# A change to a kernel

A Trainium2 kernel in raw Bass. Each change is traced through the code before it is run; then its result is given, and at the end why.

## The inputs

From the reference program:

~~~python
kernel_name = 'mk_decoder_preln_d1_seqx_r4_a7e439'
~~~

The reference program's inputs, by name, type and shape:

~~~text
x: float32 [4, 512, 512]
itok_BxS_13_99985: int32 [4, 512]
ctx_2048: float32 [4, 512, 512]
L0_attn_Wqk: float32 [512, 512]
L0_attn_bqk: float32 [512]
L0_attn_Wv: float32 [512, 512]
L0_attn_bv: float32 [512]
L0_attn_Wu: float32 [512, 512]
L0_attn_bu: float32 [512]
L0_attn_Wo: float32 [512, 512]
L0_attn_bo: float32 [512]
L0_attn_ln_g: float32 [512]
L0_attn_ln_b: float32 [512]
L0_ffn_W_up: float32 [2048, 512]
L0_ffn_W_gate: float32 [2048, 512]
L0_ffn_W_down: float32 [512, 2048]
~~~

## The kernel

This version passes the check below. Parts that the changes do not touch are left out, as marked.

~~~python
from contextlib import ExitStack
import numpy as np
import concourse.bass as bass
from concourse import mybir
ALU = mybir.AluOpType
ACT = mybir.ActivationFunctionType
AX = mybir.AxisListType
F32 = mybir.dt.float32
F16 = mybir.dt.float16
BF16 = mybir.dt.bfloat16
I32 = mybir.dt.int32
P = 128
B, S, D = 4, 512, 512
FF = 2048
K = D // P
T = S // P
NT = B * T
HD = 32
E = 4
VOCAB = 25000
SLOTS = NT + E - 1
# ... lines 22 to 24 left out
LN_EPS = 1e-5
Q_EPS = 1e-8
PARTS = ((0, 0), (1, 0), (0, 1))
def decoder(nc, x, itok, ctx_w, Wqk, bqk, Wv, bv, Wu, bu, Wo, bo, ln_g, ln_b, W_up, W_gate, W_down, out):
    es = ExitStack()
    def sb(name, shape, dt=F32):
        return es.enter_context(nc.sbuf_tensor(name, shape, dt))
    def sem(name):
        return es.enter_context(nc.semaphore(name))
# ... lines 34 to 42 left out
    xs_dram = nc.dram_tensor("sorted_tokens", ((SLOTS + 1) * P, D), F32, kind="Internal").ap()
    ys_dram = nc.dram_tensor("sorted_outputs", (SLOTS * P, D), F32, kind="Internal").ap()
    xs_v = xs_dram.rearrange("(c p) d -> p c d", p=P)
    ys_v = ys_dram.rearrange("(c p) d -> p c d", p=P)
# ... lines 47 to 51 left out
    nrm = sb("nrm", [P, T, D])
    n2 = sb("n2", [P, T, D])
# ... lines 54 to 56 left out
    kvm = sb("kvm", [P, K, P])
# ... lines 58 to 62 left out
    ident = sb("ident", [P, P])
    ident_b = sb("ident_b", [P, P], BF16)
    ones = sb("ones", [P, P])
    tri = sb("tri", [P, P])
    halfs = sb("halfs", [P, T])
    st = [sb(f"st{i}", [P, T, 6]) for i in range(3)]
    mv = [sb(f"mv{i}", [P, T, 2]) for i in range(3)]
    ve = [sb(f"ve{i}", [P, T]) for i in range(3)]
    rs = [sb(f"rs{i}", [P, T]) for i in range(3)]
# ... lines 72 to 83 left out
    pos_now = sb("pos_now", [P, T], I32)
# ... lines 85 to 89 left out
    ge, member, before = rt[:, 0:E + 1], rt[:, E + 1:2 * E + 1], rt[:, 2 * E + 1:3 * E + 1]
    scan = region[:, 5, 1, 0:2 * E * NT].rearrange("p (i e c) -> p i e c", i=2, e=E)
    qT, kk, vv, uT, on = [region[:, i] for i in range(5)]
# ... lines 93 to 95 left out
    signs = w_att[:].rearrange("p a b c d -> p (a b c d)")[:, 0:6 * FF].bitcast(BF16).rearrange(
# ... lines 97 to 101 left out
    xs_slot = [n2[:, i] for i in range(3)]
    ys_slot = [n2[:, 3], a32[:, 0], a32[:, 1]]
# ... lines 104 to 106 left out
    hid = tA
    ps = [es.enter_context(nc.psum_tensor(f"bank{i}", [P, 512], F32)) for i in range(8)]
    acc, tr, kv_ps, o_ps, prep = ps[0:2], ps[2:4], ps[4], ps[5:7], ps[7]
# ... lines 110 to 118 stand in the diff
        q_mm q_exp q_clip q_elu tn_mm n_aff a_mul a_hi a_lo v_mm v_bias v_act wo_mm x1_done
        x2_stat x2_aggr x2_norm pos_copied tk_mm k_copy u_mm u_act kv_mm kv_evac o_mm o_copy o_stat o_aggr o_norm
        tx_mm xs_hi xs_lo z_mm z_act h_mul th_mm h_hi h_lo y_mm y_evac sign_a sign_b unit_mm unit_copy
        y_added x3_stat x3_aggr x3_norm t3_mm x3_hi x3_lo pos3_copied
        up_mm gate_mm up_act hid_mul hid_hi hid_lo down_mm out_made""".split()
    s = {n: sem(n) for n in names}
    def wait_apart(eng, name, value):
        if not isinstance(value, int):
            eng.lower_val(value)
        eng.wait_ge(s["zero_src"], 1)
        eng.wait_ge(s[name], value)
    block = es.enter_context(nc.Block())
    @block.sync
    def _(sp):
        for t in range(T):
            sp.dma_start(resid[:, t], x_v[:, t]).then_inc(s[f"x_first{t}"], 16)
        sp.dma_start(att_slot[0], att_v[0]).then_inc(s["att_in0"], 16)
        for i, v in enumerate((bqk, bu, ln_g, ln_b)):
            sp.dma_start(cols[:, i], column(v), allow_slow_non_contiguous=True).then_inc(s["cols_in"], 16)
        sp.dma_start(tok[:, :], tok_v, allow_slow_non_contiguous=True).then_inc(s["tok_in"], 16)
        for m in (1, 2, 3):
            sp.dma_start(att_slot[m], att_v[m]).then_inc(s[f"att_in{m}"], 16)
        sp.dma_start(bv_bc[:, :], bv.partition_broadcast(P)).then_inc(s["rows_in"], 16)
        sp.dma_start(bo_bc[:, :], bo.partition_broadcast(P)).then_inc(s["rows_in"], 16)
        sp.dma_start(resid[:, T:NT], x_v[:, T:NT]).then_inc(s["x_rest"], 16)
        def expert_weights(b):
            sp.dma_start(stage[:, 0], ctx_v[:, bass.ds(b, 1)].rearrange("p a r d -> p (a r) d")).then_inc(
# ... lines 146 to 149 left out
        def weights(b, first):
            if first:
                sp.wait_ge(s["w_lo"], 1)
                expert_weights(b)
                sp.wait_ge(s["w_lo"], 2)
                summed_unit(b, 0, 1)
                sp.wait_ge(s["zero_src"], 1)
                with sp.Fori(0, (SLOTS + 1) // 2) as i:
                    sp.dma_start(xs_v[:, bass.ds(2 * i, 2)], a32[:, :, :]).then_inc(s["zeroed"], 16)
            else:
                sp.wait_ge(s["abs_done"], 3 * b - 1)
                expert_weights(b)
                sp.wait_ge(s["abs_done"], 3 * b)
                summed_unit(b, 0, 1)
            sp.wait_ge(s["ctx_mm"], 4 * b + 4)
            summed_unit(b, 1, 0)
            sp.wait_ge(s["abs_done"], 3 * b + 1)
# ... lines 167 to 170 left out
        def unit(g, j):
            sp.dma_start(unit_slot[j], unit_v[j][:, bass.ds(g, 1)].rearrange("p a r d -> p (a r) d")).then_inc(
                s[f"unit_in{j}"], 16)
        def sorted_tile(i, slot):
            sp.dma_start(xs_slot[slot], xs_v[:, bass.ds(i, 1)].rearrange("p a d -> p (a d)")).then_inc(
                s[f"xs_in{slot}"], 16)
        sp.wait_ge(s["abs_done"], 3 * B - 1)
# ... lines 178 to 184 stand in the diff
            unit(1, j)
        sp.wait_ge(s["scattered"], 16 * NT)
        for i in range(3):
            sorted_tile(i, i)
        with sp.Fori(2, 4) as g:
            for j in range(3):
                sp.wait_ge(s["sign_b"], 3 * (g - 1) + j + 1)
                unit(g, j)
                sp.wait_ge(s["tx_mm"], 3 * (g - 2) + j + 1)
                sorted_tile(3 * (g - 1) + j, j)
        with sp.Fori(2, 5) as g:
            for j in range(3):
                sp.wait_ge(s["tx_mm"], 3 * g + j + 1)
                sorted_tile(3 * g + j + 3, j)
# ... lines 199 to 204 stand in the diff
                sp.dma_start(out_v[:, bass.ds(T * b + t, 1)].rearrange("p a d -> p (a d)"), out_slot[t]).then_inc(
                    s[f"out_done{t}"], 16)
        for t in range(T):
            sp.wait_ge(s[f"out_done{t}"], 16 * B)
    @block.gpsimd
    def _(pool):
        pool.memset(ones[:, :], 1.0).then_inc(s["pool_const"], 1)
        pool.memset(halfs[:, :], -0.5).then_inc(s["pool_const"], 1)
        pool.wait_ge(s["pool_const"], 2)
        pool.affine_select(out=ident[:, :], in_=ones[:, :], compare_op=ALU.is_equal, fill=0.0, base=0,
                           pattern=[[-1, P]], channel_multiplier=1).then_inc(s["ident_made"], 1)
        pool.affine_select(out=tri[:, :], in_=ones[:, :], compare_op=ALU.is_gt, fill=0.0, base=0,
                           pattern=[[1, P]], channel_multiplier=-1).then_inc(s["pool_const"], 1)
        pool.memset(a32[:, :, :], 0.0).then_inc(s["zero_src"], 1)
        def late_constants():
            pool.memset(head_mask[:, :, :], 1.0).then_inc(s["pool_const"], 1)
            pool.wait_ge(s["pool_const"], 4)
            hm = head_mask[:].rearrange("p k (j e) -> p k j e", e=HD)
            pool.affine_select(out=hm, in_=hm, compare_op=ALU.is_ge, fill=0.0, base=0,
                               pattern=[[0, K], [-HD, P // HD], [0, HD]], channel_multiplier=1).then_inc(s["pool_const"], 1)
            pool.wait_ge(s["pool_const"], 5)
            pool.affine_select(out=hm, in_=hm, compare_op=ALU.is_ge, fill=0.0, base=HD - 1,
# ... lines 227 to 262 stand in the diff
                s[f"ys_out{slot}"], 16)
# ... lines 264 to 283 stand in the diff
            for t in range(T):
                act.wait_ge(s["t1_mm"], T * b1 + t + 1)
                act.activation(xT[:, 0, :, t * P:(t + 1) * P], tr[t % 2].rearrange("p (k s) -> p k s", k=K),
                               ACT.Copy).then_inc(s["x_hi"], 1)
# ... lines 288 to 303 left out
        def v_act(b, t):
            act.wait_ge(s["v_bias"], T * b + t + 1)
            act.activation(vv[:, t], vv[:, t], ACT.Silu).then_inc(s["v_act"], 1)
        def magnitudes(b, j):
            slot, n = ((1, 1), (0, 2), (1, 2))[j]
# ... lines 309 to 315 stand in the diff
                    act.wait_ge(s["q_elu"], K * b + m - 1)
                act.activation(tmp[:, m % 2], acc[m % 2][:, :], ACT.Exp, bias=cols[:, 0, m:m + 1]).then_inc(s["q_exp"], 1)
            if first:
# ... lines 319 to 338 left out
            act.wait_ge(s["kv_mm"], b)
            for t in range(T):
                act.wait_ge(s["tk_mm"], T * b + t + 1)
                act.activation(kk[:, t], tr[t % 2][:, :], ACT.Copy).then_inc(s["k_copy"], 1)
            ctx_hi(b, 0 if first else 3)
            magnitudes(b, 0)
            act.wait_ge(s["a_mul"], K * b)
            for m in range(K):
                act.wait_ge(s["u_mm"], K * b + m + 1)
                act.activation(uT[:, m], acc[m % 2][:, :], ACT.Silu, bias=cols[:, 1, m:m + 1]).then_inc(s["u_act"], 1)
                if first and m < 3:
# ... lines 350 to 356 stand in the diff
                act.activation(on[:, t], o_ps[t % 2][:, :], ACT.Copy).then_inc(s["o_copy"], 1)
            magnitudes(b, 2)
        def unit_copies(g, j):
            for r in range(T):
                act.wait_ge(s["unit_mm"], T * (3 * g + j) + r + 1)
                if j < 2:
                    dst, src = tern[j][:, bass.ds(T * g + r, 1)].rearrange("p a n -> p (a n)"), q_ps[r][:, :]
                else:
                    dst, src = tern[j][:, T * r:T * r + T, bass.ds(P * g, P)], q_ps[r].rearrange("p (c d) -> p c d", c=T)
                act.activation(dst, src, ACT.Copy).then_inc(s["unit_copy"], 1)
        split(0)
# ... lines 368 to 384 stand in the diff
            act.activation(xsT[:, 0], tx_ps[:, :], ACT.Copy).then_inc(s["xs_hi"], 1)
        def tile_step(i, quant):
            act.wait_ge(s["z_mm"], i + 1)
            act.wait_ge(s["h_mul"], i)
            act.activation(sil, z_ps[:, :], ACT.Silu, scale=1.0 / CTX_SCALE).then_inc(s["z_act"], 1)
            xs_hi(i + 1)
            if quant is not None:
                unit_copies(*quant)
            act.wait_ge(s["th_mm"], i + 1)
# ... lines 394 to 400 stand in the diff
        with act.Fori(7, SLOTS) as i:
            tile_step(i, None)
        def x3_hi(b, t, bank=t3_ps):
            act.wait_ge(s["t3_mm"], T * b + t + 1)
            act.activation(x3T[:, bass.ds(b, 1), 0, :, bass.ds(t * P, P)].rearrange("p a k s -> p (a k) s"),
                           bank[:, :].rearrange("p (k s) -> p k s", k=K), ACT.Copy).then_inc(s["x3_hi"], 1)
        def group(b, t, first, nxt):
            for cc in range(4):
# ... lines 409 to 413 left out
                if not (first and cc < 2):
                    act.wait_ge(s["down_mm"], cf - 1)
                act.activation(hid[:, cc % 2, 0], h32, ACT.Copy).then_inc(s["hid_hi"], 1)
# ... lines 417 to 420 left out
        def batch3(b, first, nxt):
            group(b, 0, first, nxt)
            with act.Fori(1, T) as t:
                group(b, t, False, nxt)
        batch3(0, True, True)
        with act.Fori(1, B - 1) as b:
            batch3(b, False, True)
# ... lines 428 to 453 stand in the diff
                cut = slice(t * P, (t + 1) * P)
                dve.tensor_tensor(xT[:, 1, :, cut], tr[t % 2].rearrange("p (k s) -> p k s", k=K),
                                  xT[:, 0, :, cut], ALU.subtract).then_inc(s["x_lo"], 1)
# ... lines 457 to 495 left out
        def routing_positions():
            a = 0
            route(dve.tensor_tensor(before[:, :, :], before[:, :, :], scan[:, a], ALU.add))
            for e in range(E):
                dve.tensor_scalar(ge[:, e], before[:, e], base[:, e:e + 1], None, ALU.add).then_inc(s["route_step"], 1)
# ... lines 501 to 509 left out
                dve.tensor_scalar(te_f[:, e], starts[:, :], base[0:1, e:e + 1], None, ALU.is_ge).then_inc(s["route_step"], 1)
            step[0] += E - 1
            dve.wait_ge(s["route_step"], step[0])
# ... lines 513 to 520 stand in the diff
        routing_members()
        dve.wait_ge(s["cols_in"], 64)
        def gated_mul(b, k):
            if k == 0:
                dve.wait_ge(s["zeroed"], 16 * ((SLOTS + 1) // 2))
# ... lines 526 to 533 left out
        def v_bias(b, t):
            dve.wait_ge(s["v_mm"], T * b + t + 1)
            dve.tensor_tensor(vv[:, t], acc[t % 2][:, :], bv_bc[:, :], ALU.add).then_inc(s["v_bias"], 1)
        def head_norm(b):
            dve.wait_ge(s["rs_o"], 2 * b + 2)
            for t in range(T):
                normalise(1, on[:, t], on[:, t], t, "o_norm")
        def residual(b, t):
# ... lines 542 to 554 stand in the diff
        def ctx_lo(b, k):
            dve.wait_ge(s["ctx_hi"], 4 * b + k + 1)
            hi = w_moe[:, bass.ds(b, 1), 0, k].rearrange("p a d -> p (a d)")
            lo = w_moe[:, bass.ds(b, 1), 1, k].rearrange("p a d -> p (a d)")
            dve.scalar_tensor_tensor(out=lo, in0=prep[:, :], scalar=CTX_SCALE, in1=hi, op0=ALU.mult,
                                     op1=ALU.subtract).then_inc(s["ctx_lo"], 1)
        def q_elu(b, m):
            dve.wait_ge(s["q_exp"], K * b + m + 1)
            dve.tensor_scalar(tmp[:, m % 2], tmp[:, m % 2], 1.0, -1.0, ALU.min, ALU.add).then_inc(s["q_clip"], 1)
# ... lines 564 to 570 stand in the diff
            if not first:
                head_norm(b - 1)
            q_elu(b, 2)
            q_elu(b, 3)
            dve.wait_ge(s["kv_mm"], b)
            if first:
# ... lines 577 to 584 left out
            else:
# ... lines 586 to 598 left out
                v_bias(b, 3)
                ctx_lo(b, 1)
# ... lines 601 to 623 stand in the diff
                dve.wait_ge(s["unit_mm"], T * (3 * g + j - 2))
# ... lines 625 to 634 stand in the diff
        dve.wait_ge(s["abs_mm"], 1)
        dve.tensor_scalar(qs[:, :], prep[:, 0:3], 1.0 / (FF * D), Q_EPS, ALU.mult, ALU.add).then_inc(s["scale_step"], 1)
# ... lines 637 to 647 left out
        gated_mul(B - 1, 0)
        for k in range(1, K):
# ... lines 650 to 664 stand in the diff
        def y_copy(i, slot, uses):
            dve.wait_ge(s["y_mm"], i + 1)
# ... lines 667 to 685 stand in the diff
            for j in range(3):
                tile_step(3 * g + j + 1, None, j, g)
        dve.wait_ge(s["scattered"], 16 * NT)
        dve.tensor_copy(pos_now[:, :], pos[:, 0:T]).then_inc(s["pos3_copied"], 1)
        y_copy(SLOTS - 1, 0, 6)
        def x3_lo(b, t, bank=t3_ps):
            dve.wait_ge(s["x3_hi"], T * b + t + 1)
            cut = bass.ds(t * P, P)
# ... lines 694 to 712 stand in the diff
            dve.wait_ge(s["y_in"], (i - T) * 16 + 16)
            dve.tensor_tensor(x_tile(i), n2[:, 0], x_tile(i), ALU.add).then_inc(s["y_added"], 1)
            wait_apart(dve, "y_added", i + 1)
            dve.bn_stats(st[0][:, 0], x_tile(i)).then_inc(s["x3_stat"], 1)
            wait_apart(dve, "x3_stat", i + 1)
            dve.bn_aggr(mv[0][:, 0], st[0][:, 0]).then_inc(s["x3_aggr"], 1)
        def x3_normalise(b, t):
            i = T * b + t
            dve.wait_ge(s["rs3"], 2 * (i - T) + 2)
            dve.wait_ge(s["t3_mm"], i)
            normalise(0, nrm[:, 0], x_tile(i), 0, "x3_norm")
        def next_pos(i):
            dve.tensor_copy(pos_now[:, 0:1], pos[:, bass.ds(i, 1)]).then_inc(s["pos3_copied"], 1)
        def finish(b):
            dve.wait_ge(s["down_mm"], C * b + C)
            for t in range(T):
                dve.wait_ge(s[f"out_done{t}"], 16 * b)
                dve.scalar_tensor_tensor(out=out_slot[t], in0=ffy_ps[t][:, :], scalar=hk[:, 1:2],
                                         in1=x_tile(T * b + t), op0=ALU.mult, op1=ALU.add).then_inc(s["out_made"], 1)
        def group(b, t, begins, first, nxt, more):
            for cc in range(4):
# ... lines 734 to 749 left out
                dve.tensor_tensor(hid[:, cc % 2, 1], h32, hid[:, cc % 2, 0], ALU.subtract).then_inc(s["hid_lo"], 1)
# ... lines 751 to 757 left out
        with dve.Fori(1, B - 1) as b:
            batch3(b, False, True)
        batch3(B - 1, False, False)
        finish(B - 1)
    @block.tensor
    def _(pe):
        def transposes(dst, src, m=None):
            for i in range(4):
                last = pe.transpose(dst[:, i * P:(i + 1) * P], src(i), ident[:, :])
            return last
        def product(dst, lhs, rhs):
            n = 0
            for k in range(K):
                for i, j in PARTS:
                    last = pe.matmul(dst, lhs(i, j, k), rhs(i, j, k), start=(n == 0), stop=(n == 3 * K - 1))
                    n += 1
            return last
        def first_norm(b1):
            for t in range(T):
                pe.wait_ge(s["x_norm"], T * b1 + t + 1)
                if t >= 2:
                    pe.wait_ge(s["x_lo"], T * b1 + t - 1)
                transposes(tr[t % 2], lambda k: nrm[:, t, k * P:(k + 1) * P]).then_inc(s["t1_mm"], 1)
# ... lines 781 to 791 stand in the diff
        def project(b, bank_free):
            pe.wait_ge(s["w_lo"], 4)
            pe.wait_ge(s["a_lo"], K * b + K)
            for t in range(T):
                if t < 2:
                    if bank_free is not None:
                        pe.wait_ge(s["v_bias"], bank_free + t)
                else:
                    pe.wait_ge(s["x1_done"], T * b + t - 1)
# ... lines 801 to 807 stand in the diff
                if m < 2:
                    if not first:
# ... lines 810 to 814 left out
            if first:
                routing_sums()
# ... lines 817 to 823 stand in the diff
                    pe.wait_ge(s["q_elu"], K * b + 3 + t)
                else:
                    pe.wait_ge(s["v_bias"], T * b + t - 1)
                cut = slice(t * P, (t + 1) * P)
                product(acc[t % 2][:, :], lambda i, j, k: xT[:, i, k, cut],
                        lambda i, j, k: w_att[:, 1, j, k]).then_inc(s["v_mm"], 1)
            if not first:
# ... lines 831 to 833 left out
            for t in range(T):
                if t < 2:
                    if first:
                        pe.wait_ge(s["x_lo"], 3 + t)
                    else:
                        pe.wait_ge(s["n_aff"], K * (b - 1) + 3 + t)
                else:
                    pe.wait_ge(s["k_copy"], T * b + t - 1)
                transposes(tr[t % 2], lambda k: qT[:, k, t * P:(t + 1) * P]).then_inc(s["tk_mm"], 1)
# ... lines 843 to 848 left out
            for m in range(K):
                if m < 2:
                    if first:
                        pe.wait_ge(s["v_bias"], 3 + m)
                    else:
                        pe.wait_ge(s["x1_done"], T * (b - 1) + 3 + m)
# ... lines 855 to 858 left out
                if first and m < 3:
                    ctx_part(b, m + 1)
            pe.wait_ge(s["k_copy"], T * b + T)
            pe.wait_ge(s["v_act"], T * b + T)
            pe.wait_ge(s["kv_evac"], b)
            if first:
                pe.wait_ge(s["route_read"], 1)
            for m in range(K):
                cut = slice(m * P, (m + 1) * P)
# ... lines 868 to 874 stand in the diff
                    if not first:
                        pe.wait_ge(s["o_copy"], T * (b - 1) + 3 + t)
                else:
                    pe.wait_ge(s["o_copy"], T * b + t - 1)
                for k in range(K):
                    cut = slice(k * P, (k + 1) * P)
                    last = pe.matmul(o_ps[t % 2][:, cut], qT[:, k, t * P:(t + 1) * P], kvm[:, k], start=True, stop=True)
                last.then_inc(s["o_mm"], 1)
        def routing_sums():
            pe.wait_ge(s["route_step"], E + 3)
            pe.wait_ge(s["pool_const"], 3)
            flat = member[:, :, :].rearrange("p e c -> p (e c)")
            n = E * NT
            pe.matmul(kv_ps[:, 0:n], ones[:, :], flat, start=True, stop=True).then_inc(s["route_mm"], 1)
# ... lines 889 to 896 stand in the diff
                        last = pe.matmul(q_ps[r][:, cut], signs[:, j, h, r, cut], ident_b[:, :],
                                         start=(h == 0), stop=(h == 1))
# ... lines 899 to 917 stand in the diff
            transposes(tx_ps, lambda k: xs_slot[slot][:, k * P:(k + 1) * P]).then_inc(s["tx_mm"], 1)
        def expert(i):
            return pe.value_load(tile_expert[0:1, bass.ds(i, 1)], min_val=0, max_val=E - 1)
        def moe(dst, lhs, e):
            return product(dst, lambda i, j, k: lhs[:, i, k * P:(k + 1) * P],
                           lambda i, j, k: w_moe[:, bass.ds(e, 1), j, k].rearrange("p a d -> p (a d)"))
        def second(i):
            e = expert(i)
            pe.wait_ge(s["h_lo"], i + 1)
            pe.wait_ge(s["y_evac"], i)
            moe(y_ps[:, :], hT, e).then_inc(s["y_mm"], 1)
        def tile_step(i, quant, slot, slot_count, first):
            e = expert(i)
            pe.wait_ge(s["xs_lo"], i + 1)
            pe.wait_ge(s["h_mul"], i)
            moe(z_ps[:, :], xsT, e).then_inc(s["z_mm"], 1)
            xs_transpose(i + 1, slot, slot_count)
            if not first:
                second(i - 1)
            if quant is not None:
                unit_transposes(*quant)
            pe.wait_ge(s["h_mul"], i + 1)
# ... lines 940 to 946 stand in the diff
        with pe.Fori(2, 6) as g:
            for j in range(3):
                tile_step(3 * g + j + 1, None, (j + 2) % 3, g + 1 + (j + 2) // 3, False)
        second(SLOTS - 1)
        def x3_transpose(i, t, bank):
            pe.wait_ge(s["x3_norm"], i + 1)
            if bank is t3_ps:
                pe.wait_ge(s["x3_lo"], i)
            transposes(bank, lambda k: nrm[:, t, k * P:(k + 1) * P]).then_inc(s["t3_mm"], 1)
        def two_pass(dst, w, cf_c, b):
            for k in range(K):
                for i in range(2):
                    last = pe.matmul(dst, w[:, bass.ds(cf_c, 1), k * P:(k + 1) * P].rearrange("p a n -> p (a n)"),
                                     x3T[:, bass.ds(b, 1), i, k].rearrange("p a s -> p (a s)"),
                                     start=(k == 0 and i == 0), stop=(k == K - 1 and i == 1))
            return last
        def down(cf, c, parity, start, stop):
            pe.wait_ge(s["hid_lo"], cf + 1)
            for t in range(T):
                for i in range(2):
                    last = pe.matmul(ffy_ps[t][:, :], hid[:, parity, i, t * P:(t + 1) * P],
                                     tern[2][:, bass.ds(c, 1)].rearrange("p a n -> p (a n)"),
                                     start=(start and i == 0), stop=(stop and i == 1))
            last.then_inc(s["down_mm"], 1)
        def group(b, t, begins, first, nxt):
            for cc in range(4):
                c = 4 * t + cc
                cf = C * b + c
                begin = first and cc == 0
# ... lines 976 to 992 left out
        pe.wait_ge(s["unit_copy"], 12 * T)
        def batch3(b, first, nxt):
            pe.wait_ge(s["x3_lo"], T * b + T)
# ... lines 996 to 1020 left out
~~~

## The check

Each version is built for the chip and then run in the instruction-level simulator with its race detector on. The run must end, and the outputs must be finite and agree with the reference within bounds. A version can fail by a data race, a semaphore race, a deadlock, NaN or inf, wrong values, a read of memory that it has not written, or a refusal by the build. The simulator fills memory that was never written with NaN and refuses most reads of bytes that still belong to an earlier tile.

## Change 1, to the kernel above

~~~diff
--- before.py
+++ after.py
@@ -110,9 +110,9 @@
     z_ps, y_ps, tx_ps, th_ps, q_ps = ps[0], ps[1], ps[2], ps[3], ps[4:8]
     ffy_ps, up_ps, gate_ps, t3_ps = ps[0:4], ps[4], ps[5], ps[6]
     names = """x_first0 x_first1 x_first2 x_first3 x_rest cols_in rows_in tok_in att_in0 att_in1 att_in2 att_in3 stage_in0 stage_in1
-        zeroed scattered xs_in0 xs_in1 xs_in2 unit_in0 unit_in1 unit_in2 ys_out0 ys_out1 ys_out2 y_in y_in_first0 y_in_first1 y_in_first2 y_in_first3
+        zeroed scattered xs_in0 xs_in1 xs_in2 unit_in0 unit_in1 unit_in2 ys_out0 ys_out1 ys_out2 ys_out_last y_in y_in_first0 y_in_first1 y_in_first2 y_in_first3
         out_done0 out_done1 out_done2 out_done3
-        ident_made pool_const zero_src starts_made bias_added rs1 rs_o rs2 rs3 rs3_first
+        ident_made pool_const zero_src starts_made bias_added rs1_first rs1 rs_o rs2 rs2_last rs3 rs3_first
         w_hi w_lo ctx_mm ctx_hi ctx_lo abs_done abs_mm scale_step
         route_step route_mm route_read route_ready
         x_stat x_aggr x_norm t1_mm x_hi x_lo
@@ -178,7 +178,7 @@
         unit(0, 0)
         sp.wait_ge(s["abs_done"], 3 * B)
         unit(0, 1)
-        sp.wait_ge(s["t1_mm"], T * (B + 1))
+        sp.wait_ge(s["t1_mm"], T * B)
         unit(0, 2)
         for j in range(3):
             sp.wait_ge(s["sign_b"], j + 1)
@@ -199,6 +199,8 @@
         for i in (18, 19):
             sp.wait_ge(s["tx_mm"], i - 2)
             sorted_tile(i, i % 3)
+        sp.wait_ge(s["y_evac"], SLOTS)
+        sp.dma_start(ys_v[:, SLOTS - 1], ys_slot[0]).then_inc(s["ys_out_last"], 16)
         with sp.Fori(0, B) as b:
             for t in range(T):
                 sp.wait_ge(s["out_made"], T * b + t + 1)
@@ -227,36 +229,43 @@
                                pattern=[[0, K], [HD, P // HD], [0, HD]], channel_multiplier=-1).then_inc(s["pool_const"], 1)
             pool.tensor_copy(ident_b[:, :], ident[:, :]).then_inc(s["pool_const"], 1)
             pool.iota(starts_i[:, :], pattern=[[P, SLOTS]], base=0, channel_multiplier=0).then_inc(s["starts_made"], 1)
-        def rsqrt(i, aggr, n, done, k, wait):
+        def rsqrt(i, aggr, wait, tiles, done, k):
             wait_apart(pool, aggr, wait)
-            pool.tensor_scalar(ve[i][:, 0:n], mv[i][:, 0:n, 1], LN_EPS, 0.0, ALU.add, ALU.add).then_inc(s[done], 1)
+            pool.tensor_scalar(ve[i][:, tiles], mv[i][:, tiles, 1], LN_EPS, 0.0, ALU.add, ALU.add).then_inc(s[done], 1)
             pool.wait_ge(s[done], 2 * k + 1)
-            pool.tensor_tensor(rs[i][:, 0:n], ve[i][:, 0:n], halfs[:, 0:n], ALU.pow).then_inc(s[done], 1)
-        def project(b):
-            rsqrt(2, "x2_aggr", T, "rs2", b, T * b + T)
-            for t in range(T):
-                wait_apart(pool, "x2_norm", T * b + t + 1)
-                pool.indirect_dma_start(xs_dram, bass.IndirectOffsetOnAxis(ap=pos_now[:, t:t + 1], axis=0),
-                                        n2[:, t], None).then_inc(s["scattered"], 16)
-        def batch(b, first):
+            pool.tensor_tensor(rs[i][:, tiles], ve[i][:, tiles], halfs[:, tiles], ALU.pow).then_inc(s[done], 1)
+        def rsqrt_tile(i, aggr, n0, t, done):
+            rsqrt(i, aggr, n0 + t + 1, slice(t, t + 1), done, t)
+        def scatter(b, t):
+            wait_apart(pool, "x2_norm", T * b + t + 1)
+            pool.indirect_dma_start(xs_dram, bass.IndirectOffsetOnAxis(ap=pos_now[:, t:t + 1], axis=0),
+                                    n2[:, t], None).then_inc(s["scattered"], 16)
+        def batch(b, first, last):
             pool.wait_ge(s["x_norm"], T * b + T)
             for t in range(T):
                 xt = resid[:, bass.ds(T * b + t, 1)].rearrange("p a d -> p (a d)")
                 pool.tensor_tensor(xt, xt, bo_bc[:, :], ALU.add).then_inc(s["bias_added"], 1)
             if not first:
-                pool.wait_ge(s["pos_copied"], b)
-                project(b - 1)
-            rsqrt(0, "x_aggr", T, "rs1", b + 1, T * b + 2 * T)
-            rsqrt(1, "o_aggr", T, "rs_o", b, T * b + T)
-        rsqrt(0, "x_aggr", T, "rs1", 0, T)
+                rsqrt(2, "x2_aggr", T * b, slice(0, T), "rs2", b - 1)
+                for t in range(T):
+                    scatter(b - 1, t)
+            if not last:
+                rsqrt(0, "x_aggr", T * b + 2 * T, slice(0, T), "rs1", b)
+            rsqrt(1, "o_aggr", T * b + T, slice(0, T), "rs_o", b)
+        for t in range(T):
+            rsqrt_tile(0, "x_aggr", 0, t, "rs1_first")
         late_constants()
         pool.wait_ge(s["rows_in"], 32)
-        batch(0, True)
+        batch(0, True, False)
         pool.wait_ge(s["zeroed"], 16 * ((SLOTS + 1) // 2))
-        with pool.Fori(1, B) as b:
-            batch(b, False)
-        pool.wait_ge(s["pos_copied"], B)
-        project(B - 1)
+        with pool.Fori(1, B - 1) as b:
+            batch(b, False, False)
+        batch(B - 1, False, True)
+        rsqrt_tile(2, "x2_aggr", T * (B - 1), 0, "rs2_last")
+        for t in range(1, T):
+            rsqrt_tile(2, "x2_aggr", T * (B - 1), t, "rs2_last")
+            scatter(B - 1, t - 1)
+        scatter(B - 1, T - 1)
         def store(i, slot, j):
             pool.wait_ge(s["y_evac"], j)
             pool.dma_start(ys_v[:, bass.ds(i, 1)].rearrange("p a d -> p (a d)"), ys_slot[slot]).then_inc(
@@ -264,20 +273,21 @@
         with pool.Fori(0, 6) as g:
             for j in range(3):
                 store(3 * g + j, j, 3 * g + j + 1)
-        store(SLOTS - 1, 0, SLOTS)
-        for slot, n in enumerate((7, 6, 6)):
-            pool.wait_ge(s[f"ys_out{slot}"], 16 * n)
+        for slot in range(3):
+            pool.wait_ge(s[f"ys_out{slot}"], 16 * 6)
+        pool.wait_ge(s["ys_out_last"], 16)
         for t in range(T):
             pool.wait_ge(s["pos3_copied"], 1)
             pool.indirect_dma_start(n2[:, t], None, ys_dram,
                                     bass.IndirectOffsetOnAxis(ap=pos_now[:, t:t + 1], axis=0)).then_inc(
                                         s[f"y_in_first{t}"], 16)
-        rsqrt(0, "x3_aggr", T, "rs3_first", 0, T)
+        for t in range(T):
+            rsqrt_tile(0, "x3_aggr", 0, t, "rs3_first")
         with pool.Fori(T, NT) as i:
             wait_apart(pool, "pos3_copied", i - T + 2)
             pool.indirect_dma_start(n2[:, 0], None, ys_dram,
                                     bass.IndirectOffsetOnAxis(ap=pos_now[:, 0:1], axis=0)).then_inc(s["y_in"], 16)
-            rsqrt(0, "x3_aggr", 1, "rs3", i - T, i + 1)
+            rsqrt(0, "x3_aggr", i + 1, slice(0, 1), "rs3", i - T)
     @block.scalar
     def _(act):
         def first_norm(b1):
@@ -309,7 +319,7 @@
             act.wait_ge(s[f"stage_in{slot}"], 32 * b + 16 * n)
             act.activation(stage[:, slot], stage[:, slot], ACT.Abs,
                            accum_out=absacc[:, j, bass.ds(b, 1)]).then_inc(s["abs_done"], 1)
-        def batch(b, first):
+        def batch(b, first, last):
             for m in range(K):
                 act.wait_ge(s["q_mm"], K * b + m + 1)
                 if not first or m >= 2:
@@ -350,7 +360,8 @@
                     ctx_hi(b, m + 1)
                 if m == 2:
                     magnitudes(b, 1)
-            first_norm(b + 1)
+            if not last:
+                first_norm(b + 1)
             act.wait_ge(s["tn_mm"], K * b)
             for t in range(T):
                 act.wait_ge(s["o_mm"], T * b + t + 1)
@@ -368,17 +379,17 @@
         first_norm(0)
         split(1)
         act.wait_ge(s["cols_in"], 64)
-        batch(0, True)
-        with act.Fori(1, B) as b:
-            batch(b, False)
+        batch(0, True, False)
+        with act.Fori(1, B - 1) as b:
+            batch(b, False, False)
+        batch(B - 1, False, True)
         affine(B - 1, 0)
         for k in range(1, K):
             affine(B - 1, k)
             gated_hi(B - 1, k - 1)
         gated_hi(B - 1, K - 1)
-        for g in range(2):
-            for j in range(3):
-                unit_copies(g, j)
+        for g, j in ((0, 0), (0, 1), (0, 2), (1, 0), (1, 1)):
+            unit_copies(g, j)
         def xs_hi(i):
             act.wait_ge(s["tx_mm"], i + 1)
             act.wait_ge(s["z_mm"], i)
@@ -394,7 +405,7 @@
             act.wait_ge(s["y_mm"], i)
             act.activation(hT[:, 0], th_ps[:, :], ACT.Copy).then_inc(s["h_hi"], 1)
         xs_hi(0)
-        tile_step(0, None)
+        tile_step(0, (1, 2))
         with act.Fori(0, 2) as g:
             for j in range(3):
                 tile_step(3 * g + j + 1, (g + 2, j))
@@ -428,26 +439,25 @@
         batch3(B - 1, False, False)
     @block.vector
     def _(dve):
-        def stats(i, src, stat, aggr, n0, ready=None):
-            for t in range(T):
-                if ready:
-                    wait_apart(dve, *ready(t))
-                dve.bn_stats(st[i][:, t], src(t)).then_inc(s[stat], 1)
-            wait_apart(dve, stat, n0 + T)
-            for t in range(T):
-                dve.bn_aggr(mv[i][:, t], st[i][:, t]).then_inc(s[aggr], 1)
+        def tile_stats(i, t, src, stat):
+            dve.bn_stats(st[i][:, t], src).then_inc(s[stat], 1)
+        def aggregate(i, t, stat, n, aggr):
+            wait_apart(dve, stat, n)
+            dve.bn_aggr(mv[i][:, t], st[i][:, t]).then_inc(s[aggr], 1)
         def normalise(i, dst, src, t, done):
             dve.tensor_scalar(dst, src, mv[i][:, t, 0:1], rs[i][:, t:t + 1], ALU.subtract, ALU.mult).then_inc(s[done], 1)
         def x_tile(n):
             return resid[:, bass.ds(n, 1)].rearrange("p a d -> p (a d)")
-        def first_norm_a(b1, wrap, ready=None):
-            n0 = T * wrap
-            stats(0, lambda t: x_tile(n0 + t), "x_stat", "x_aggr", T * b1, ready)
-        def first_norm_b(b1, wrap):
-            dve.wait_ge(s["rs1"], 2 * b1 + 2)
+        def first_stats(b1):
+            for t in range(T):
+                tile_stats(0, t, x_tile(T * b1 + t), "x_stat")
+            for t in range(T):
+                aggregate(0, t, "x_stat", T * b1 + T, "x_aggr")
+        def first_norm(b1):
+            dve.wait_ge(s["rs1"], 2 * b1)
             dve.wait_ge(s["t1_mm"], T * b1)
             for t in range(T):
-                normalise(0, nrm[:, t], x_tile(T * wrap + t), t, "x_norm")
+                normalise(0, nrm[:, t], x_tile(T * b1 + t), t, "x_norm")
         def first_norm_lo(b1):
             for t in range(T):
                 dve.wait_ge(s["x_hi"], T * b1 + t + 1)
@@ -513,8 +523,18 @@
             route(dve.tensor_tensor(te_f[:, 0], te_f[:, 1], te_f[:, 2], ALU.add))
             route(dve.tensor_tensor(te_f[:, 1], te_f[:, 0], te_f[:, 3], ALU.add))
             dve.tensor_copy(tile_expert[:, :], te_f[:, 1]).then_inc(s["route_ready"], 1)
-        first_norm_a(0, 0, lambda t: (f"x_first{t}", 16))
-        first_norm_b(0, 0)
+        def first_tile(t):
+            wait_apart(dve, f"x_first{t}", 16)
+            tile_stats(0, t, x_tile(t), "x_stat")
+            aggregate(0, t, "x_stat", t + 1, "x_aggr")
+        def first_tile_norm(t):
+            dve.wait_ge(s["rs1_first"], 2 * t + 2)
+            normalise(0, nrm[:, t], x_tile(t), t, "x_norm")
+        first_tile(0)
+        for t in range(1, T):
+            first_tile(t)
+            first_tile_norm(t - 1)
+        first_tile_norm(T - 1)
         split(0)
         first_norm_lo(0)
         split(1)
@@ -542,13 +562,12 @@
             dve.wait_ge(s["wo_mm"], T * b + t + 1)
             dve.wait_ge(s["bias_added"], T * b + t + 1)
             dve.tensor_tensor(x_tile(T * b + t), acc[t % 2][:, :], x_tile(T * b + t), ALU.add).then_inc(s["x1_done"], 1)
-        def second_stats(b):
-            stats(2, lambda t: x_tile(T * b + t), "x2_stat", "x2_aggr", T * b, lambda t: ("x1_done", T * b + t + 1))
-        def second_norm(b):
-            dve.wait_ge(s["rs2"], 2 * b + 2)
+        def second_stats(b, t):
+            wait_apart(dve, "x1_done", T * b + t + 1)
+            tile_stats(2, t, x_tile(T * b + t), "x2_stat")
+        def second_norm(b, t):
             dve.wait_ge(s["scattered"], 16 * T * b)
-            for t in range(T):
-                normalise(2, n2[:, t], x_tile(T * b + t), t, "x2_norm")
+            normalise(2, n2[:, t], x_tile(T * b + t), t, "x2_norm")
         def copy_pos(b):
             dve.wait_ge(s["scattered"], 16 * T * b)
             dve.tensor_copy(pos_now[:, :], pos[:, bass.ds(T * b, T)]).then_inc(s["pos_copied"], 1)
@@ -564,7 +583,7 @@
             dve.wait_ge(s["q_clip"], K * b + m + 1)
             dve.scalar_tensor_tensor(out=qT[:, m], in0=acc[m % 2][:, :], scalar=cols[:, 0, m:m + 1],
                                      in1=tmp[:, m % 2], op0=ALU.add, op1=ALU.max).then_inc(s["q_elu"], 1)
-        def batch(b, b_next, first):
+        def batch(b, first, last):
             dve.wait_ge(s["o_mm"], T * b)
             q_elu(b, 0)
             q_elu(b, 1)
@@ -601,23 +620,35 @@
                 for t in range(T):
                     residual(b - 1, t)
                 ctx_lo(b, 2)
-                second_stats(b - 1)
-            first_norm_a(b + 1, b_next)
+                for t in range(T):
+                    second_stats(b - 1, t)
+                for t in range(T):
+                    aggregate(2, t, "x2_stat", T * b, "x2_aggr")
+            if not last:
+                first_stats(b + 1)
             if first:
                 for k in range(1, K):
                     ctx_lo(b, k)
             else:
                 ctx_lo(b, 3)
-                second_norm(b - 1)
-            first_norm_b(b + 1, b_next)
+                dve.wait_ge(s["rs2"], 2 * b)
+                for t in range(T):
+                    second_norm(b - 1, t)
+            if not last:
+                first_norm(b + 1)
             dve.wait_ge(s["kv_mm"], b + 1)
             dve.wait_ge(s["pool_const"], 7)
             dve.tensor_tensor(kvm[:].rearrange("p k e -> p (k e)"), kv_ps[:, :],
                               head_mask[:].rearrange("p k e -> p (k e)"), ALU.mult).then_inc(s["kv_evac"], 1)
-            first_norm_lo(b + 1)
+            if not last:
+                first_norm_lo(b + 1)
             if first:
                 routing_positions()
-            stats(1, lambda t: on[:, t], "o_stat", "o_aggr", T * b, lambda t: ("o_copy", T * b + t + 1))
+            for t in range(T):
+                wait_apart(dve, "o_copy", T * b + t + 1)
+                tile_stats(1, t, on[:, t], "o_stat")
+            for t in range(T):
+                aggregate(1, t, "o_stat", T * b + T, "o_aggr")
         def signs_of(g, j):
             dve.wait_ge(s[f"unit_in{j}"], 16 * (g + 1))
             if not (isinstance(g, int) and g == 0):
@@ -625,10 +656,10 @@
             dve.tensor_scalar(signs[:, j, 0], unit_slot[j], thr[:, 0, j:j + 1], None, ALU.is_gt).then_inc(s["sign_a"], 1)
             dve.tensor_scalar(signs[:, j, 1], unit_slot[j], thr[:, 1, j:j + 1], -1.0, ALU.is_lt,
                               ALU.mult).then_inc(s["sign_b"], 1)
-        batch(0, 1, True)
+        batch(0, True, False)
         with dve.Fori(1, B - 1) as b:
-            batch(b, b + 1, False)
-        batch(B - 1, 0, False)
+            batch(b, False, False)
+        batch(B - 1, False, True)
         dve.wait_ge(s["abs_done"], 3 * B)
         dve.tensor_reduce(abssum[:, :], absacc[:, :, :], AX.X, ALU.add).then_inc(s["scale_step"], 1)
         head_norm(B - 1)
@@ -650,15 +681,23 @@
             gated_mul(B - 1, k)
             gated_lo(B - 1, k - 1)
         gated_lo(B - 1, K - 1)
-        for t in range(T):
-            if t < 3:
-                signs_of(0, t)
+        signs_of(0, 0)
+        signs_of(0, 1)
+        def last_sum(t):
             residual(B - 1, t)
-        second_stats(B - 1)
+            second_stats(B - 1, t)
+            aggregate(2, t, "x2_stat", T * (B - 1) + t + 1, "x2_aggr")
+        def last_norm(t):
+            dve.wait_ge(s["rs2_last"], 2 * t + 2)
+            second_norm(B - 1, t)
+        last_sum(0)
+        for t in range(1, T):
+            last_sum(t)
+            last_norm(t - 1)
+        last_norm(T - 1)
+        signs_of(0, 2)
         signs_of(1, 0)
-        second_norm(B - 1)
         signs_of(1, 1)
-        signs_of(1, 2)
         def xs_lo(i):
             dve.wait_ge(s["xs_hi"], i + 1)
             dve.tensor_tensor(xsT[:, 1], tx_ps[:, :], xsT[:, 0], ALU.subtract).then_inc(s["xs_lo"], 1)
@@ -667,19 +706,19 @@
             dve.wait_ge(s[f"ys_out{slot}"], 16 * uses)
             dve.tensor_scalar(ys_slot[slot], y_ps[:, :], CTX_SCALE ** -2, None, ALU.mult).then_inc(s["y_evac"], 1)
         def tile_step(i, quant, prev_slot, prev_uses):
+            if quant is not None:
+                signs_of(*quant)
             dve.wait_ge(s["z_act"], i + 1)
             dve.wait_ge(s["h_hi"], i)
             dve.tensor_tensor(h32, z_ps[:, :], sil, ALU.mult).then_inc(s["h_mul"], 1)
             xs_lo(i + 1)
-            if quant is not None:
-                signs_of(*quant)
             if prev_slot is not None:
                 y_copy(i - 1, prev_slot, prev_uses)
             dve.wait_ge(s["h_hi"], i + 1)
             dve.tensor_tensor(hT[:, 1], th_ps[:, :], hT[:, 0], ALU.subtract).then_inc(s["h_lo"], 1)
         xs_lo(0)
-        tile_step(0, None, None, None)
-        with dve.Fori(0, 2) as g:
+        tile_step(0, (1, 2), None, None)
+        for g in range(2):
             for j in range(3):
                 tile_step(3 * g + j + 1, (g + 2, j), j, g)
         with dve.Fori(2, 6) as g:
@@ -694,19 +733,27 @@
             hi = x3T[:, bass.ds(b, 1), 0, :, cut].rearrange("p a k s -> p (a k) s")
             lo = x3T[:, bass.ds(b, 1), 1, :, cut].rearrange("p a k s -> p (a k) s")
             dve.tensor_tensor(lo, bank[:, :].rearrange("p (k s) -> p k s", k=K), hi, ALU.subtract).then_inc(s["x3_lo"], 1)
-        for t in range(T):
+        def sum3_tile(t):
             dve.wait_ge(s[f"y_in_first{t}"], 16)
             dve.tensor_tensor(x_tile(t), n2[:, t], x_tile(t), ALU.add).then_inc(s["y_added"], 1)
             wait_apart(dve, "y_added", t + 1)
-            dve.bn_stats(st[0][:, t], x_tile(t)).then_inc(s["x3_stat"], 1)
-        dve.wait_ge(s["x3_stat"], T)
-        for t in range(T):
-            dve.bn_aggr(mv[0][:, t], st[0][:, t]).then_inc(s["x3_aggr"], 1)
-        dve.wait_ge(s["rs3_first"], 2)
-        for t in range(T):
+            tile_stats(0, t, x_tile(t), "x3_stat")
+            aggregate(0, t, "x3_stat", t + 1, "x3_aggr")
+        def norm3_tile(t):
+            dve.wait_ge(s["rs3_first"], 2 * t + 2)
             normalise(0, nrm[:, t], x_tile(t), t, "x3_norm")
+        sum3_tile(0)
+        sum3_tile(1)
+        norm3_tile(0)
+        sum3_tile(2)
+        norm3_tile(1)
+        x3_lo(0, 0, ps[0])
+        sum3_tile(3)
+        norm3_tile(2)
+        x3_lo(0, 1, ps[1])
+        norm3_tile(3)
         dve.tensor_copy(pos_now[:, 0:1], pos[:, T:T + 1]).then_inc(s["pos3_copied"], 1)
-        for t in range(T):
+        for t in (2, 3):
             x3_lo(0, t, ps[t])
         def x3_sum(b, t):
             i = T * b + t
@@ -781,11 +828,14 @@
         def ctx_part(b, k):
             pe.wait_ge(s["ctx_lo"], 4 * b + k)
             transposes(prep, lambda r: stage[:, 0, r, k * P:(k + 1) * P]).then_inc(s["ctx_mm"], 1)
-        def head_norm(b):
+        def head_norm(b, last):
             pe.wait_ge(s["o_norm"], T * b + T)
             for k in range(K):
                 if k < 2:
-                    pe.wait_ge(s["x_lo"], T * (b + 1) + 3 + k)
+                    if last:
+                        pe.wait_ge(s["k_copy"], T * b + 3 + k)
+                    else:
+                        pe.wait_ge(s["x_lo"], T * (b + 1) + 3 + k)
                 else:
                     pe.wait_ge(s["n_aff"], K * b + k - 1)
                 transposes(tr[k % 2], lambda t: on[:, t, k * P:(k + 1) * P]).then_inc(s["tn_mm"], 1)
@@ -801,7 +851,7 @@
                 cut = slice(t * P, (t + 1) * P)
                 product(acc[t % 2][:, :], lambda i, j, k: aT[:, i, k, cut],
                         lambda i, j, k: w_att[:, 3, j, k]).then_inc(s["wo_mm"], 1)
-        def batch(b, first):
+        def batch(b, first, last):
             pe.wait_ge(s["x_lo"], T * b + T)
             pe.wait_ge(s["w_lo"], 1)
             for m in range(K):
@@ -817,7 +867,7 @@
             else:
                 pe.wait_ge(s["stage_in0"], 32 * b + 16)
                 ctx_part(b, 0)
-                head_norm(b - 1)
+                head_norm(b - 1, False)
             pe.wait_ge(s["w_lo"], 2)
             for t in range(T):
                 if t < 2:
@@ -868,7 +918,8 @@
                 for t in range(T):
                     last = pe.matmul(kv_ps[:, cut], kk[:, t, cut], vv[:, t, cut], start=(t == 0), stop=(t == T - 1))
             last.then_inc(s["kv_mm"], 1)
-            first_norm(b + 1)
+            if not last:
+                first_norm(b + 1)
             pe.wait_ge(s["kv_evac"], b + 1)
             for t in range(T):
                 if t < 2:
@@ -889,8 +940,9 @@
             pe.matmul(kv_ps[:, n:2 * n], tri[:, :], flat, start=True, stop=True).then_inc(s["route_mm"], 1)
         def unit_transposes(g, j):
             pe.wait_ge(s["sign_b"], 3 * g + j + 1)
-            pe.wait_ge(s["unit_copy"], T * (3 * g + j))
             for r in range(T):
+                if not (isinstance(g, int) and g == 0 and j == 0):
+                    pe.wait_ge(s["unit_copy"], T * (3 * g + j - 1) + r + 1)
                 for q in range(T):
                     cut = slice(q * P, (q + 1) * P)
                     for h in range(2):
@@ -899,19 +951,19 @@
                 last.then_inc(s["unit_mm"], 1)
         pe.wait_ge(s["ident_made"], 1)
         first_norm(0)
-        batch(0, True)
-        with pe.Fori(1, B) as b:
-            batch(b, False)
+        batch(0, True, False)
+        with pe.Fori(1, B - 1) as b:
+            batch(b, False, False)
+        batch(B - 1, False, True)
         pe.wait_ge(s["scale_step"], 1)
         pe.wait_ge(s["ctx_lo"], 4 * B)
         pe.matmul(prep[:, 0:3], ones[:, :], abssum[:, :], start=True, stop=True).then_inc(s["abs_mm"], 1)
-        head_norm(B - 1)
+        head_norm(B - 1, True)
         project(B - 1, None)
         pe.wait_ge(s["scale_step"], 2)
         pe.wait_ge(s["o_copy"], NT)
-        for g in range(2):
-            for j in range(3):
-                unit_transposes(g, j)
+        for g, j in ((0, 0), (0, 1), (0, 2), (1, 0), (1, 1)):
+            unit_transposes(g, j)
         def xs_transpose(i, slot, slot_count):
             pe.wait_ge(s[f"xs_in{slot}"], 16 * slot_count)
             pe.wait_ge(s["xs_lo"], i)
@@ -940,7 +992,7 @@
             pe.wait_ge(s["h_lo"], i)
             transposes(th_ps, lambda k: h32[:, k * P:(k + 1) * P]).then_inc(s["th_mm"], 1)
         xs_transpose(0, 0, 1)
-        tile_step(0, None, 1, 1, True)
+        tile_step(0, (1, 2), 1, 1, True)
         with pe.Fori(0, 2) as g:
             for j in range(3):
                 tile_step(3 * g + j + 1, (g + 2, j), (j + 2) % 3, g + 1 + (j + 2) // 3, False)
~~~

### Trace

1. Hunks in order.
   - Names: adds `ys_out_last`, `rs1_first`, `rs2_last`.
   - SP: `t1_mm` bound T*(B+1) becomes T*B before `unit(0, 2)`; SP stores tile 18 of ys from `ys_slot[0]`.
   - Pool: `rsqrt` takes a slice; `scatter` replaces `project`; the `pos_copied` waits go; the last batch is peeled; ys waits become 96, 96, 96 plus `ys_out_last`.
   - Act: last batch peeled without `first_norm`; unit copy (1,2) moves into `tile_step(0)`.
   - DVE: statistics per tile for the first, last and third norms; wrapped first norm removed; `signs_of` moved to the head of `tile_step`; MoE steps 1 to 6 unrolled.
   - PE: last batch peeled; `head_norm(last)` waits `k_copy`; `unit_transposes` waits per bank; (1,2) moves.

2. First norm. DVE `first_tile(t)` increments `x_stat` to t+1, waits for it, then raises `x_aggr` to t+1. Pool tile t waits `x_aggr` t+1, raises `rs1_first` to 2t+1, waits that, then to 2t+2. DVE waits 2t+2 after having issued `first_tile(t+1)`. For t=0 that is 2, for t=3 it is 8. Columns of `ve`, `rs`, `mv` and `st` are separate per t. Pool needs nothing from DVE but `x_aggr`, and its `zero_src` memset precedes. No cycle.

3. `rs1` in the loop: Pool uses k=b and `x_aggr` T*b+2T. At b=0: 8, `rs1` ends at 2, and DVE `first_norm(1)` waits 2*1. At b=2: 16 and 6, against `first_norm(3)` waiting 6. Batch 3 skips both sides. `x_norm` totals 16, and Pool batch 3 waits exactly T*3+4=16.

4. Does anything still need the removed wrapped norm? PE `head_norm(B - 1, True)` writes `tr[k]`, k<2. The last readers of `tr` in batch 3 are the Act copies to `kk`: t=2 reads `tr[0]` and gives `k_copy` 15; t=3 reads `tr[1]` and gives 16. The waits are T*3+3+k = 15 and 16. SP's bound of 16 equals four batches of `t1_mm`, the last transposes that read `nrm` before the third norm. What `unit_slot[2]` aliases is left out; the old bound suggests `nrm`, whose remaining readers that bound covers. Closed on printed lines.

5. `pos_copied` removal: can a scatter read `pos_now` before `copy_pos`? `scatter(b, t)` waits `x2_norm` T*b+t+1. The `copy_pos` calls are left out, but the old code waited `pos_copied` up to B before `project`, and no printed batch or last-norm line calls it, so the calls sit in omitted DVE stretches. Those stretches precede `second_norm` in both the batch and the tail. The Trainium skill's PSUM page says VectorE's queue is strict FIFO, and its VectorE page says the next op, if it is held, starts only after the pipe empties. An `x2_norm` increment, attached to a later DVE instruction, therefore follows the copy. The overwrite by the next `copy_pos` waits `scattered` 16*T*b. Closed, with this the most exposed dependence.

6. `rs2`. In batch b Pool waits `x2_aggr` T*b, k=b-1, and `rs2` reaches 2*b; DVE waits 2*b. For the tail, tile t waits 12+t+1 and DVE waits `rs2_last` 2t+2. Order on DVE: sum0, sum1, norm0, sum2, norm1, sum3, norm2, norm3. On Pool: r0, r1, scatter0, r2, scatter1, r3, scatter2, scatter3. r1 needs sum1, which comes before norm0; scatter0 needs norm0, which needs r0; r2 needs sum2. It runs through. `rs[2]` rewrite: `scatter(2, 3)` already waited `x2_norm` 12. The repeated wait `scattered` 192 at t=1..3 was met before scatter 13 could be issued, as that scatter follows norm0. No ambiguous increment.

7. `residual(3, t)` now comes after signs (0,0) and (0,1) only. PE `project` at t=2 waits `x1_done` 13, at t=3 14; DVE supplies them in sum0 and sum1. The norm waits need only Pool. Signs (0,2), (1,0), (1,1) keep `sign_b` in order 3, 4, 5. SP's `unit(1, 2)` needs 3 and precedes its `scattered` wait of 256, so no loop forms.

8. `unit_transposes`: for (0,1) the waits are `unit_copy` r+1; for (1,2), 4*4+r+1 = 17..20. Copy r of the previous unit is the last reader of `q_ps[r]`, so each bank is free and the neighbours are different banks. For (0,0) the dropped wait had value 0; `scale_step` 2 and `o_copy` NT guard the old contents.

9. MoE steps. Step 0: DVE signs (1,2) needs `unit_in2` 32 and `unit_mm` 12, both available. PE computes z, transposes tile 1, then unit (1,2) needs `sign_b` 6. Act produces `z_act`, xs_hi(1), then the unit copies. DVE is not waiting on the unit copy before `h_mul`. Step 1: signs (2,0) needs `unit_mm` 16 and `unit_in0` 48; SP issues it at `sign_b` 4. Step 3: signs (2,2) needs SP beyond `tx_mm` 2 and `sign_b` 6, from steps 0 and earlier. Step 6: signs (3,2) needs `unit_mm` 36, the end of PE step 3, and SP beyond `tx_mm` 5, also PE step 3. All behind. `y_copy(i-1, j, g)` waits 16*g, matching g earlier stores of slot j.

10. Last ys store: slot 0 has six Pool stores, 96; `y_copy(18, 0, 6)` waits 96; SP waits `y_evac` 19 and stores row block 18, `[P, D]` on both sides. Pool then waits all four semaphores before gathering into `n2`. Are PE reads of `xs_slot` finished? `xs_transpose(19)` is in step 18, before `second(18)`, hence before `y_evac` 19. SP has already issued tile 19, so it starves nobody.

11. Third norm: DVE sum0, sum1, norm0, sum2, norm1, lo0, sum3, norm2, lo1, norm3, lo2, lo3. Pool issues all four gathers first, then waits `x3_aggr` 1..4; `rs3_first` reaches 2t+2. lo0 needs `x3_hi` 1, then `t3_mm` 1, then `x3_norm` 1, which norm0 supplied. The first calls on PE and Act are left out; the printed helpers wait tile by tile. The second `pos3_copied` increment follows every sum, so the gather into `n2[:, 0]` and the overwrite of `pos_now` follow their readers.

12. Weighing: no count or bank disagrees. New operands are column slices of already legal ones. The riskiest access is the scatter's read of `pos_now` without `pos_copied`; `wait_apart(pool, "x2_norm", T * b + t + 1)` closes it through DVE's order. The forecast is that the version passes, with residual doubt about omitted call sites.

Verdict before the run: it passes the check (chance of passing: 77 in 100).

### Result

The version deadlocked.

~~~text
DeadlockException: Deadlock detected!
simulate(): machine quiescent with 55 timeline(s) still parked — deadlock:
  core 0 I-107: parked on SemWait { wait: SyncWait { sync_type: semaphore, id: 152, ant_name: Some("abs_done"), wait_mode: sem_ge_reg, wait_value: None, wait_reg: Some("SP_tmp_96") }, receive_overhead_ns: 0 }
  core 0 I-1683: parked on SemWait { wait: SyncWait { sync_type: semaphore, id: 163, ant_name: Some("x_hi"), wait_mode: sem_ge_imm, wait_value: Some(5), wait_reg: None }, receive_overhead_ns: 7 }
  core 0 I-3227: parked on SemWait { wait: SyncWait { sync_type: semaphore, id: 190, ant_name: Some("o_copy"), wait_mode: sem_ge_imm, wait_value: Some(1), wait_reg: None }, receive_overhead_ns: 29 }
[cut]
~~~

## Trying a fix

The printed part of the message (it is cut) shows `x_hi` 5, DVE's `first_norm_lo(1)` at t=0, and `o_copy` 1, PE's wait in `batch(0, True, False)` at t=2. PE should reach that wait only after `first_norm(1)`, whose t=2 needs `x_lo` 5, which follows `x_hi` 5. So PE skipped `first_norm(1)`. The new parameter `last` is rebound by `last = pe.matmul(kv_ps[:, cut], ...)`; `if not last:` then tests an instruction, which is true. `t1_mm` stays 4, Act waits for 5, and neither `x_hi` 5 nor `o_copy` 1 comes. SP's `abs_done` wait is likely for `magnitudes(0, 2)`, behind them. The flag must survive the body. Renaming it also covers left-out assignments. PE's `head_norm` and the other engines' printed batches never rebind theirs.

~~~diff
--- before.py
+++ after.py
@@ -852,5 +852,5 @@
                 product(acc[t % 2][:, :], lambda i, j, k: aT[:, i, k, cut],
                         lambda i, j, k: w_att[:, 3, j, k]).then_inc(s["wo_mm"], 1)
-        def batch(b, first, last):
+        def batch(b, first, final):
             pe.wait_ge(s["x_lo"], T * b + T)
             pe.wait_ge(s["w_lo"], 1)
@@ -919,5 +919,5 @@
                     last = pe.matmul(kv_ps[:, cut], kk[:, t, cut], vv[:, t, cut], start=(t == 0), stop=(t == T - 1))
             last.then_inc(s["kv_mm"], 1)
-            if not last:
+            if not final:
                 first_norm(b + 1)
             pe.wait_ge(s["kv_evac"], b + 1)
~~~

With `final` untouched, PE issues `first_norm(b + 1)` in batches 0 to 2, so `t1_mm` reaches 16 and Act and DVE get their transposes; only the peeled batch skips it. All calls pass the flag by position, so the rename adds no count or space. The deadlock came in batch 0, so everything later is untested: the scatters without `pos_copied`, the moved unit copies and the aliases in left-out lines may hide a second fault. A pass is more likely than not. Chance of passing: 77 in 100.

The patched version passed the check.

The pass confirms the cause: with the flag named `final`, PE issues `first_norm(b + 1)` in batches 0 to 2 and the deadlock is gone (the patched version was not run on a chip). The patch cures the fault, adds no wait and gives up no part of the change. Renaming the matmul result in the `kv_mm` loop would be another place to mend. That SP's `abs_done` wait is for `magnitudes(0, 2)` rests on left-out lines, as the try says.

## Why change 1 failed

A Python function has one binding per local name, and a test reads the latest one; an ordinary object is truthy. Before the change, PE's `batch(b, first)` used `last` only for the newest matmul and called `first_norm(b + 1)` without a test, so the reuse did no harm. On a chip the failing program would wait forever too, since no instruction raises `t1_mm` further (not run).

The trace in hindsight. No step visited the PE hunk that adds `if not last:` before `first_norm(b + 1)`. Step 1 noted for PE "last batch peeled", as if the parameter still held its flag. The context lines of that hunk show `last.then_inc(s["kv_mm"], 1)` immediately above the test, so reading the name's latest binding would have shown the fault.

Step 3's "Batch 3 skips both sides" is true, since it speaks of Pool and DVE, where no printed line rebinds the name. Its total of 16 for `x_norm` is never reached in the failing version: `x_norm` stays at 8, because DVE stops in `first_norm_lo(1)`, waiting for `x_hi` 5. Step 4's "four batches of `t1_mm`" is false there: PE emits only one, so the bound of 16 is unreachable. Step 12's "no count or bank disagrees" falls with it.

Step 5 leaned on the pipe drain, although the Trainium skill's VectorE page says that the drain is not a data-visibility fence. The patched version leaves those lines as they were and passed. Recounting steps 6, 8 and 9 finds no wrong number.

To carry over. When a change adds a flag parameter to a builder function, search that function's body for assignments to the same name before the flag is tested, and derive which instructions are emitted from the rebound value.
